# A change to a kernel

A Trainium2 kernel in Tile for eight cores. Each change is traced through the code before it is run; then its result is given, and at the end why.

## The inputs

From the reference program:

~~~python
kernel_name = 'mk_adj_preln_d1_adj_768_a9e594'
def setup_float32(seed: int = 0):
    np.random.seed(seed)
    _w = jnp.asarray
    def _rec_inputs():
        import jax
        import jax.numpy as jnp
        _gk = jax.random.key(0)
        x = -0.0004039 + 1 * jax.random.normal(jax.random.fold_in(_gk, 1), (128, 64, 768), jnp.float32)
        _a = jax.random.bernoulli(jax.random.fold_in(_gk, 2), 0.0625, (128, 64, 64))
        _a = jnp.logical_or(_a, jnp.swapaxes(_a, -1, -2))
        _a = jnp.logical_or(_a, jnp.eye(64, dtype=bool))
        _af = _a.astype(jnp.float32)
        adj = _af
        return x, adj
    x, adj = _rec_inputs()
    def _L0_gnn_setup():
        import jax, jax.numpy as jnp
        import numpy as np
        B, S, H, L = (32, 512, 768, 2)
        def _layer_norm(z, a, b, eps=0.001):
            mu = jnp.mean(z, axis=-1, keepdims=True)
            sigma = jnp.std(z, axis=-1, keepdims=True, ddof=1)
            return (z - mu) / (sigma + eps) * a + b
        key = jax.random.key(0)
        ks = jax.random.split(key, 6)
        hidden_state = jax.random.normal(ks[0], (B, S, H), dtype=jnp.float32)
        adjacency_matrix = (jax.random.uniform(ks[1], (B, S, S)) < 0.2).astype(jnp.float32)
        W_left = 0.05 * jax.random.normal(ks[2], (L, H, H), dtype=jnp.float32)
        W_right = 0.05 * jax.random.normal(ks[3], (L, H, H), dtype=jnp.float32)
        W_lin = 0.05 * jax.random.normal(ks[4], (L, H, H), dtype=jnp.float32)
        b_lin = jnp.zeros((L, H), dtype=jnp.float32)
        ln_a = jnp.ones((L, H), dtype=jnp.float32)
        ln_b = jnp.zeros((L, H), dtype=jnp.float32)
        return {'hidden_state': hidden_state, 'adjacency_matrix': adjacency_matrix, 'W_left': W_left, 'W_right': W_right, 'W_lin': W_lin, 'b_lin': b_lin, 'ln_a': ln_a, 'ln_b': ln_b}
    _L0_gnn_all = _L0_gnn_setup()
    _L0_gnn_in = {k: v for k, v in _L0_gnn_all.items() if k in ('W_left', 'W_right', 'W_lin', 'b_lin', 'ln_a', 'ln_b', )}
    del _L0_gnn_all
    return {
        "x": x,
        "adj": adj,
        "L0_gnn_W_left": _L0_gnn_in["W_left"],
        "L0_gnn_W_right": _L0_gnn_in["W_right"],
        "L0_gnn_W_lin": _L0_gnn_in["W_lin"],
        "L0_gnn_b_lin": _L0_gnn_in["b_lin"],
        "L0_gnn_ln_a": _L0_gnn_in["ln_a"],
        "L0_gnn_ln_b": _L0_gnn_in["ln_b"],
    }
def setup_inputs():
    return {k: jnp.asarray(v).astype(jnp.bfloat16) for k, v in setup_float32(0).items()}
~~~

## The kernel

This version passes the check below.

~~~python
import math
from contextlib import ExitStack
from concourse import bass, mybir
from concourse.libnrt import (
    PhysicalAddress,
    get_dma_mask_from_physical,
    logical_to_physical_core_id,
)
from concourse.masks import make_identity
BF = mybir.dt.bfloat16
F32 = mybir.dt.float32
ACT = mybir.ActivationFunctionType
ALU = mybir.AluOpType
P = 128
D = 768
KC = 6
S = 64
NT = 8
VIA_DRAM = {0, 1, 2, 3}
SPLIT_FROM = 5
N_WARM = 9
def input_shard_spec():
    s = ("core_a", "core_b", "hbm")
    return {"x": (s, None, None), "adj": (s, None, None)}
def kernel(tc, ins, outs):
    nc = tc.nc
    x = ins["x"][:, :, :].rearrange("b s d -> (b s) d").rearrange("(t p) d -> p t d", p=P)
    adj = ins["adj"]
    wl_d, wr_d, wn_d = (ins["L0_gnn_" + k] for k in ("W_left", "W_right", "W_lin"))
    b_d, a_d, lb_d = (ins["L0_gnn_" + k] for k in ("b_lin", "ln_a", "ln_b"))
    out_v = (
        outs[0][:, :, :]
        .rearrange("b s d -> (b s) d")
        .rearrange("(r t p) d -> p r t d", r=8, p=P)
    )
    temper = 1.0 / math.sqrt(D)
    with (
        tc.sbuf_pool(name="const", bufs=1) as cp,
        tc.sbuf_pool(name="work", bufs=2) as wp,
        tc.psum_pool(name="pbig", bufs=4) as pbig,
        tc.psum_pool(name="pq", bufs=3) as pq,
        tc.psum_pool(name="pu", bufs=1) as pu,
        tc.tile_pool(name="dram", bufs=1, space=bass.MemoryType.DRAM) as dp,
    ):
        warm = cp.tile([P, 2], F32, name="warm")
        nc.vector.memset(warm[:], 0.0)
        nc.scalar.activation(warm[:], warm[:], ACT.Exp)
        ident = cp.tile([P, P], BF, name="ident")
        make_identity(nc, ident[:])
        dummy = cp.tile([P, 512], BF, name="dummy")
        nc.vector.memset(dummy[:], 0.0)
        half = cp.tile([P, 1], F32, name="half")
        nhalf = cp.tile([P, 1], F32, name="nhalf")
        nc.gpsimd.memset(half[:], 0.5)
        nc.gpsimd.memset(nhalf[:], -0.5)
        xt = cp.tile([P, NT, D], BF, name="xt")
        wq = [cp.tile([P, 2, KC, D], BF, name=f"wq{l}") for l in range(2)]
        wt = [cp.tile([P, KC, D], BF, name=f"wt{l}") for l in range(2)]
        ws = [cp.tile([P, 2, 4, 3, 384], BF, name=f"ws{l}") for l in range(2)]
        def load_w(dst, src):
            nc.sync.dma_start(out=dst, in_=src.rearrange("(c p) h -> p c h", p=P))
        def load_wt(l):
            nc.sync.dma_start_transpose(out=wt[l][:], in_=wn_d[l])
        adj_t = cp.tile([P, 4, P], BF, name="adj_t")
        adj_n = cp.tile([P, NT, S], BF, name="adj_n")
        lnrow = cp.tile([2 * KC, P], BF, name="lnrow")
        bias_bc = cp.tile([P, 2, D], BF, name="bias_bc")
        a1_bc = cp.tile([P, D], BF, name="a1_bc")
        b1_bc = cp.tile([P, D], BF, name="b1_bc")
        def bcast(ap):
            return ap.unsqueeze(0).to_broadcast([P, D])
        for t in range(2):
            nc.sync.dma_start(out=xt[:, t, :], in_=x[:, t, :])
        load_w(wq[0][:, 0, :, :384], wl_d[0][:, :384])
        load_w(wq[0][:, 0, :, 384:], wl_d[0][:, 384:])
        load_w(wq[0][:, 1], wr_d[0])
        nc.sync.dma_start(out=xt[:, 2:4, :], in_=x[:, 2:4, :])
        adj_r = adj[:, :, :].rearrange("(a m) i j -> a i m j", a=2)
        adj_nr = adj[:, :, :].rearrange("(t a) j i -> a j t i", a=2)
        load_wt(0)
        for a in range(2):
            nc.sync.dma_start(
                out=adj_t[a * S : (a + 1) * S].rearrange("i g (b j) -> i (g b) j", b=2),
                in_=adj_r[a],
            )
        for a in range(2):
            nc.sync.dma_start(out=adj_n[a * S : (a + 1) * S], in_=adj_nr[a])
        nc.sync.dma_start(out=xt[:, 4:, :], in_=x[:, 4:, :])
        def first_stats(ts):
            res = []
            for t in ts:
                mv = wp.tile([P, 2], F32, name="mv0", bufs=4)
                st = wp.tile([P, 2, 6], F32, name="st0")
                for j in range(2):
                    nc.vector.bn_stats(st[:, j, :], xt[:, t, j * 384 : (j + 1) * 384])
                nc.vector.bn_aggr(mv[:], st[:])
                rs = wp.tile([P, 1], F32, name="rs0", bufs=4)
                nc.vector.tensor_scalar_add(rs[:], mv[:, 1:2], 1e-5)
                nc.gpsimd.tensor_tensor(rs[:], rs[:], nhalf[:], op=ALU.pow)
                res.append((t, mv, rs))
            return res
        def first_shift(stats):
            res = []
            for t, mv, rs in stats:
                nm = wp.tile([P, 1], F32, name="nm0", bufs=4)
                nc.vector.scalar_tensor_tensor(
                    nm[:], mv[:, 0:1], -1.0, rs[:], op0=ALU.mult, op1=ALU.mult
                )
                res.append((t, rs, nm))
            return res
        def first_relu(t, rs, nm):
            h = wp.tile([P, D], BF, name="h0", bufs=2)
            nc.scalar.activation(h[:], xt[:, t, :], ACT.Relu, bias=nm[:], scale=rs[:])
            return h
        def head_norms():
            mv = [wp.tile([P, 2], F32, name="mv0", bufs=4) for _ in range(2)]
            st = [wp.tile([P, 2, 6], F32, name="st0") for _ in range(2)]
            rs = [wp.tile([P, 1], F32, name="rs0", bufs=4) for _ in range(2)]
            h = [wp.tile([P, D], BF, name="h0", bufs=2) for _ in range(2)]
            dg = [wp.tile([P, P], BF, name="dg", bufs=2) for _ in range(2)]
            def bn(t, j):
                nc.vector.bn_stats(st[t][:, j, :], xt[:, t, j * 384 : (j + 1) * 384])
            def center(t):
                nc.vector.bn_aggr(mv[t][:], st[t][:])
                nc.vector.tensor_scalar_add(rs[t][:], mv[t][:, 1:2], 1e-5)
                nc.gpsimd.tensor_tensor(rs[t][:], rs[t][:], nhalf[:], op=ALU.pow)
                nc.vector.tensor_scalar(
                    h[t][:], xt[:, t, :], mv[t][:, 0:1], 0.0, op0=ALU.subtract, op1=ALU.max
                )
            def diag(t):
                nc.vector.tensor_scalar_mul(dg[t][:], ident[:], rs[t][:])
            bn(0, 0)
            bn(0, 1)
            center(0)
            bn(1, 0)
            diag(0)
            bn(1, 1)
            yield h[0], dg[0]
            center(1)
            diag(1)
            yield h[1], dg[1]
        def head_flip(h, dg, hT, pool, name):
            for i in range(3):
                c0 = 2 * i
                pt = pool.tile([P, 512], F32, name=name)
                for c in range(2):
                    nc.tensor.matmul(
                        pt[:, c * P : (c + 1) * P],
                        h[:, (c0 + c) * P : (c0 + c + 1) * P],
                        dg[:],
                        start=True,
                        stop=True,
                    )
                dst = hT[:, c0 : c0 + 2]
                src = pt[:, :256].rearrange("p (c t) -> p c t", c=2)
                if i == 1:
                    nc.vector.tensor_copy(dst, src)
                else:
                    nc.scalar.copy(dst, src)
        def dma_flip(h, hT):
            nc.sync.dma_start_transpose(out=hT, in_=h[:])
        adjT = cp.tile([P, NT, S], BF, name="adjT")
        mask = cp.tile([P, NT, 2, S], BF, name="mask")
        lnT = cp.tile([P, 2 * KC], F32, name="lnT")
        def masks():
            pt = pq.tile([P, 512], F32, name="q")[:].bitcast(BF)
            for g in range(4):
                nc.tensor.transpose(pt[:, g * P : (g + 1) * P], adj_t[:, g, :], ident[:])
            ln = pt[:, 4 * P : 4 * P + 2 * KC]
            nc.tensor.transpose(ln, lnrow[:], ident[: 2 * KC, : 2 * KC])
            nc.vector.tensor_copy(
                adjT[:].rearrange("p (a g) i -> p g a i", a=2),
                pt[:, : 4 * P].rearrange("p (g a i) -> p g a i", g=4, a=2),
            )
            nc.vector.tensor_copy(lnT[:], ln)
            for b in range(2):
                r = slice(b * S, (b + 1) * S)
                nc.gpsimd.affine_select(
                    out=mask[r, :, 1, :], in_=adjT[r], pattern=[[0, NT], [-1, S]],
                    compare_op=ALU.is_ge, fill=0.0, base=0, channel_multiplier=1,
                )
                nc.gpsimd.affine_select(
                    out=mask[r, :, 0, :], in_=adj_n[r], pattern=[[0, NT], [1, S]],
                    compare_op=ALU.is_gt, fill=0.0, base=0, channel_multiplier=-1,
                )
        cnt = {"hl": 0, "et": 0}
        def q_part(l, hT, ps, b, sides):
            v = ps[:].rearrange("p (m a s i) -> p m a s i", m=2, a=2, s=2)
            for s in sides:
                for m in range(2):
                    c = (2 * b + m) * P
                    for k in range(KC):
                        nc.tensor.matmul(
                            v[:, m, :, s, :],
                            wq[l][:, 1 - s, k, c : c + P],
                            hT[:, k, :].rearrange("p (a i) -> p a i", a=2),
                            start=k == 0,
                            stop=k == KC - 1,
                        )
        def q_evac(q, ps, b, dve=False):
            dst = q[:, b * 512 : (b + 1) * 512]
            if dve:
                nc.vector.tensor_copy(dst, ps[:])
            else:
                nc.scalar.copy(dst, ps[:])
        def q_bank(l, hT, q, b, dve=False):
            ps = pq.tile([P, 512], F32, name="q")
            q_part(l, hT, ps, b, (1, 0))
            q_evac(q, ps, b, dve)
        def weight_sum(l, w, i, k, eng):
            def blk(o, c):
                return wq[l][:, w, 3 * c + k, o * 384 : (o + 1) * 384]
            d = ws[l][:, w, :, k, :]
            a, b, op = (
                (blk(1, 0), blk(1, 1), ALU.add),
                (d[:, 0], blk(0, 0), ALU.subtract),
                (blk(0, 0), blk(1, 0), ALU.subtract),
                (blk(0, 1), d[:, 1], ALU.subtract),
            )[i]
            eng.tensor_tensor(d[:, i], a, b, op=op)
        def weight_sum_all(l, w, i, eng):
            v = wq[l][:, w].rearrange("p (c k) (o x) -> p o c k x", c=2, o=2)
            d = ws[l][:, w]
            a, b, op = (
                (v[:, 1, 0], v[:, 1, 1], ALU.add),
                (d[:, 0], v[:, 0, 0], ALU.subtract),
                (v[:, 0, 0], v[:, 1, 0], ALU.subtract),
                (v[:, 0, 1], d[:, 1], ALU.subtract),
            )[i]
            eng.tensor_tensor(d[:, i], a, b, op=op)
        def token_sums(hs, eng):
            tt = wp.tile([P, 4, 3, P], BF, name="tt", bufs=2)
            lo = [h[:, 0:3, :] for h in hs]
            hi = [h[:, 3:6, :] for h in hs]
            eng.tensor_tensor(tt[:, 0], lo[1], lo[0], op=ALU.subtract)
            eng.tensor_tensor(tt[:, 1], hi[1], tt[:, 0], op=ALU.subtract)
            eng.tensor_tensor(tt[:, 3], hi[0], tt[:, 1], op=ALU.subtract)
            eng.tensor_tensor(tt[:, 2], hi[1], lo[1], op=ALU.subtract)
            return tt
        class Wino:
            def __init__(self, l, w, hs, tt, qs, pool, name):
                self.l, self.w, self.hs, self.tt, self.qs = l, w, hs, tt, qs
                self.x, self.y, self.v = (
                    pool.tile([P, 512], F32, name=name)[:, :384] for _ in range(3)
                )
            def a(self, o, c):
                return wq[self.l][:, self.w, 3 * c : 3 * c + 3, o * 384 : (o + 1) * 384]
            def s(self, i):
                return ws[self.l][:, self.w, i]
            def b(self, c, t):
                return self.hs[t][:, 3 * c : 3 * c + 3, :]
            def mm(self, dst, a, b, first=True):
                for m in range(3):
                    for k in range(3):
                        nc.tensor.matmul(
                            dst[:, m * P : (m + 1) * P],
                            a[:, k, m * P : (m + 1) * P],
                            b[:, k, :],
                            start=first and m == 0 and k == 0,
                            stop=m == 2 and k == 2,
                            skip_group_check=not first,
                        )
            def put(self, o, t, a, b):
                dst = self.qs[t][:].rearrange("p (c a s i) -> p c a s i", c=KC, a=2, s=2)
                shape = dict(m=3, a=2)
                nc.vector.tensor_tensor(
                    dst[:, 3 * o : 3 * o + 3, :, 1 - self.w, :],
                    a.rearrange("p (m a i) -> p m a i", **shape),
                    b.rearrange("p (m a i) -> p m a i", **shape),
                    op=ALU.add,
                )
            def keep(self):
                kept = wp.tile([P, 384], F32, name="kept", bufs=4)
                nc.scalar.copy(kept[:], self.x)
                return kept[:]
            def p1(self):
                self.mm(self.x, self.a(0, 0), self.b(0, 0))
                self.u1 = self.keep()
            def p2(self):
                self.mm(self.y, self.a(0, 1), self.b(1, 0))
            def put11(self):
                self.put(0, 0, self.u1, self.y)
            def p4(self):
                self.mm(self.v, self.a(1, 1), self.tt[:, 3])
            def p6(self):
                self.mm(self.x, self.s(1), self.tt[:, 1], False)
            def keep2(self):
                self.u2 = self.keep()
            def p5(self):
                self.mm(self.y, self.s(0), self.tt[:, 0])
            def p7(self):
                self.mm(self.x, self.s(2), self.tt[:, 2], False)
                self.u3 = self.keep()
            def put2(self):
                self.put(1, 1, self.u3, self.y)
                self.put(1, 0, self.u3, self.v)
            def p3(self):
                self.mm(self.y, self.s(3), self.b(1, 1), False)
                self.put(0, 1, self.u2, self.y)
        def hlin_mm(l, hT, j, ks=range(KC), ps=None):
            if ps is None:
                ps = pbig.tile([P, 512], F32, name="big")
            for k in ks:
                nc.tensor.matmul(
                    ps[:, :384],
                    hT[:, k, :],
                    wt[l][:, k, j * 384 : (j + 1) * 384],
                    start=k == 0,
                    stop=k == KC - 1,
                )
            return ps
        def hlin_add(l, ps, ht, j):
            r = slice(j * 384, (j + 1) * 384)
            nc.vector.tensor_tensor(ht[:, r], ps[:, :384], bias_bc[:, l, r], op=ALU.add)
        def hlin_half(l, hT, ht, j):
            hlin_add(l, hlin_mm(l, hT, j), ht, j)
        def hlin_new():
            ht = hlins[cnt["hl"] % 4]
            cnt["hl"] += 1
            return ht
        def hlin_of(l, hT):
            ht = hlin_new()
            for j in range(2):
                hlin_half(l, hT, ht, j)
            return ht
        def u_of(ts, hTs, qs):
            for i in range(len(ts)):
                qv = qs[i][:].rearrange("p (k a c) -> p k a c", k=KC, a=2)
                for k in range(KC - 1, -1, -1):
                    for a in range(2):
                        for h in range(2):
                            r = slice(a * S + h * 32, a * S + h * 32 + 32)
                            c = slice(h * 32, h * 32 + 96)
                            nc.tensor.matmul(
                                up[r, i, c],
                                hTs[i][:, k, r],
                                qv[:, k, a, c],
                                start=k == KC - 1,
                                stop=k == 0,
                            )
            return up[:].rearrange("p t (s i) -> p t s i", s=2)
        def softmax_of(ts, up, between=None):
            e = exp_of(ts, up)
            if between:
                between()
            return weights_of(ts, e)
        def exp_of(ts, up):
            return exp_act(ts, exp_in(ts, up))
        def exp_in(ts, up):
            n = len(ts)
            um = wp.tile([P, 2, 2, S], F32, name="um")
            nc.vector.tensor_tensor(
                um[:, :n], up[:, :n], mask[:, ts[0] : ts[0] + n], op=ALU.mult
            )
            us = wp.tile([P, 2, S], F32, name="us")
            nc.vector.tensor_tensor(us[:, :n], um[:, :n, 0, :], um[:, :n, 1, :], op=ALU.add)
            return us
        def exp_act(ts, us):
            n = len(ts)
            e = wp.tile([P, 2, S], BF, name="e")
            nc.scalar.activation(e[:, :n], us[:, :n], ACT.Exp, scale=temper)
            return e
        def weights_of(ts, e):
            res = []
            for i in range(len(ts)):
                et = ets[cnt["et"] % NE]
                cnt["et"] += 1
                for a in range(2):
                    r = slice(a * S, (a + 1) * S)
                    nc.vector.tensor_tensor(
                        et[r, a * S : (a + 1) * S], e[r, i], adjT[r, ts[i]], op=ALU.mult
                    )
                res.append(et)
            return res
        def ctx_stats(et, hl):
            st = wp.tile([P, 2, 6], F32, name="st")
            mv = wp.tile([P, 2], F32, name="mv", bufs=4)
            sm = wp.tile([P, 1], F32, name="sm", bufs=4)
            sg = wp.tile([P, 1], F32, name="sg", bufs=4)
            pss = [None, None]
            for j in (1, 0):
                pss[j] = pbig.tile([P, 512], F32, name="big")
                nc.tensor.matmul(
                    pss[j][:, : 384 + j],
                    et[:],
                    hl[:, j * 384 : (j + 1) * 384 + j],
                    start=True,
                    stop=True,
                )
                nc.vector.bn_stats(st[:, j, :], pss[j][:, :384])
            nc.vector.bn_aggr(mv[:], st[:])
            nc.gpsimd.tensor_tensor(sg[:], mv[:, 1:2], half[:], op=ALU.pow)
            nc.vector.tensor_scalar(
                sm[:], pss[1][:, 384:385], 1e-10, 1e-3, op0=ALU.add, op1=ALU.mult
            )
            return pss, mv, sm, sg
        def ctx_scale(stt):
            pss, mv, sm, sg = stt
            nc.vector.scalar_tensor_tensor(
                sm[:], sg[:], math.sqrt(D / (D - 1)), sm[:], op0=ALU.mult, op1=ALU.add
            )
            rs = wp.tile([P, 1], F32, name="rs", bufs=4)
            nc.vector.reciprocal(rs[:], sm[:])
            return rs
        def ctx_shift(stt, rs):
            nm = wp.tile([P, 1], F32, name="nm", bufs=4)
            nc.vector.scalar_tensor_tensor(
                nm[:], stt[1][:, 0:1], -1.0, rs[:], op0=ALU.mult, op1=ALU.mult
            )
            return nm
        def ctx_scale_shift(stt):
            rs = ctx_scale(stt)
            return rs, ctx_shift(stt, rs)
        def ctx_norm(stt, rs, nm):
            nt = wp.tile([P, D], BF, name="n", bufs=4)
            for j in range(2):
                nc.scalar.activation(
                    nt[:, j * 384 : (j + 1) * 384], stt[0][j][:, :384], ACT.Identity,
                    bias=nm[:], scale=rs[:],
                )
            return nt
        def relu_ln(raw, hT2):
            for k in range(KC):
                nc.scalar.activation(
                    hT2[:, k, :], raw[:, k, :], ACT.Relu,
                    bias=lnT[:, KC + k : KC + k + 1], scale=lnT[:, k : k + 1],
                )
        def final_mul(nt):
            nc.vector.tensor_tensor(nt[:], nt[:], a1_bc[:], op=ALU.mult)
        def final_bias(nt, eng=nc.vector):
            eng.tensor_tensor(nt[:], nt[:], b1_bc[:], op=ALU.add)
        def final_add(t, nt):
            o = cp.tile([P, D], BF, name=f"o{t}")
            nc.vector.scalar_tensor_tensor(
                o[:], nt[:], 0.0, xt[:, t, :], op0=ALU.max, op1=ALU.add
            )
            return o[:]
        def final(t, nt):
            final_mul(nt)
            final_bias(nt)
            return final_add(t, nt)
        def fast_scale(stt, halves=(0, 1)):
            pss, mv = stt[0], stt[1]
            t1 = wp.tile([P, D], F32, name="fa", bufs=1)
            for j in halves:
                r = slice(j * 384, (j + 1) * 384)
                nc.vector.scalar_tensor_tensor(
                    t1[:, r], pss[j][:, :384], mv[:, 0:1], a1_bc[:, r],
                    op0=ALU.subtract, op1=ALU.mult,
                )
            return t1, ctx_scale(stt)
        def fast_out(t, t1, rs, c0, w):
            r = slice(c0, c0 + w)
            t2 = wp.tile([P, w], BF, name=f"fb{w}", bufs=2)
            o = cp.tile([P, w], BF, name=f"o{t}_{c0}")
            nc.vector.scalar_tensor_tensor(
                t2[:], t1[:, r], rs[:], b1_bc[:, r], op0=ALU.mult, op1=ALU.add
            )
            nc.vector.scalar_tensor_tensor(
                o[:], t2[:], 0.0, xt[:, t, r], op0=ALU.max, op1=ALU.add
            )
            return o[:]
        hT1 = [wp.tile([P, KC, 2 * P], BF, name="hT", bufs=6) for _ in range(4)]
        hT2 = [None] * 4
        def view(hTs, t):
            return hTs[t // 2][:, :, (t % 2) * P : (t % 2 + 1) * P]
        PIECES = [(t, 0, D) for t in range(NT - 1)] + [(NT - 1, 0, 384), (NT - 1, 384, 384)]
        rooms = [
            [wq[0][:].rearrange("p a k d -> p (a k d)"), 0],
            [ws[0][:].rearrange("p a i k d -> p (a i k d)"), 0],
            [wt[0][:].rearrange("p k d -> p (k d)"), 0],
        ]
        parts = []
        n_sems = 0
        for i, (t, _, w) in enumerate(PIECES):
            split = [(1, 3), (4, 4)] if t >= SPLIT_FROM else [(1, 7)]
            row = []
            for r0, nr in split:
                if t in VIA_DRAM:
                    slots = dp.tile([nr, P, w], BF, name=f"recv{i}_{r0}")[:]
                else:
                    for room in rooms:
                        if room[1] + nr * w <= room[0].shape[-1]:
                            break
                    slots = room[0][:, room[1] : room[1] + nr * w]
                    slots = slots.rearrange("p (r w) -> p r w", w=w)
                    room[1] += nr * w
                row.append((r0, nr, slots, n_sems))
                n_sems += 1
            parts.append(row)
        cell = {}
        def open_exchange(stack):
            cell["cc"] = stack.enter_context(
                tc.collective(
                    replica_groups=[list(range(8))],
                    shared_outs=[part[2] for row in parts for part in row],
                    sems=n_sems,
                )
            )
        def send(t, j, o):
            cc = cell["cc"]
            p = t + j
            _, c0, w = PIECES[p]
            via = t in VIA_DRAM
            for arm in tc.SwitchCoreId([mybir.EngineType.Pool, mybir.EngineType.SP], n=256):
                rank = arm.logical % 8
                root = logical_to_physical_core_id(arm.logical - rank, arm.node_id_4)
                if rank == 0:
                    nc.sync.dma_start(out=out_v[:, 0, t, c0 : c0 + w], in_=o)
                    for r0, nr, slots, sem in parts[p]:
                        total = 0
                        for r in range(r0, r0 + nr):
                            src = logical_to_physical_core_id(arm.logical + r, arm.node_id_4)
                            total += bin(get_dma_mask_from_physical(src % 128, root)).count("1")
                        cc.wait_entry_barrier(synchronizes=[slots])
                        cc.wait_inc(cc.sems[sem], total, acquire=[slots])
                        nc.sync.dma_start(
                            out=out_v[:, r0 : r0 + nr, t, c0 : c0 + w],
                            in_=slots.rearrange("r p f -> p r f") if via else slots,
                        )
                else:
                    pa = PhysicalAddress.from_phys(root)
                    r0, _, slots, sem = [q for q in parts[p] if q[0] <= rank][-1]
                    cc.remote_dma(
                        slots[rank - r0] if via else slots[:, rank - r0, :],
                        o,
                        remote_sem=cc.sems[sem],
                        pid=pa.pnc,
                        routing_id=pa.rid,
                        dma_engine_mask=get_dma_mask_from_physical(int(arm) % 128, root),
                    )
        def new_q():
            return wp.tile([P, 2 * KC * P], BF, name="q", bufs=4)
        with tc.manual_schedule(
            engines={
                mybir.EngineType.PE,
                mybir.EngineType.Pool,
                mybir.EngineType.DVE,
                mybir.EngineType.Activation,
                mybir.EngineType.SP,
            }
        ), ExitStack() as stack:
            up = pu.tile([P, 2, 2 * S], F32, name="u")
            nc.vector.memset(up[:], 0.0)
            pw = pbig.tile([P, 512], F32, name="big")
            for _ in range(N_WARM):
                nc.tensor.matmul(pw[:], dummy[:, :P], dummy[:], start=True, stop=True)
            heads = head_norms()
            NE = 4
            ets = [cp.tile([P, P], BF, name=f"et{i}") for i in range(NE)]
            hlins = [cp.tile([P, D + 1], BF, name=f"hl{i}") for i in range(4)]
            for t in ets:
                nc.gpsimd.memset(t[:], 0.0)
            for t in hlins:
                nc.gpsimd.memset(t[:, D : D + 1], 1.0)
            prev = stats = None
            todo = [[(w, i, k) for i in (0, 1, 3, 2) for k in range(3)] for w in range(2)]
            def jobs(n, w):
                for _ in range(n):
                    if todo[w]:
                        weight_sum(1, *todo[w].pop(0), (nc.gpsimd, nc.vector)[w])
            for ui in range(6):
                l, g = divmod(ui, 4)
                ts = [2 * g, 2 * g + 1]
                hs = [view(hT1 if l == 0 else hT2, t) for t in ts]
                qs = [new_q() for _ in ts]
                steps = []
                if ui == 0:
                    first = next(heads)
                    head_flip(*first, hs[0], pq, "q")
                    banks = [pq.tile([P, 512], F32, name="q") for _ in range(3)]
                    q_part(0, hs[0], banks[0], 0, (1,))
                    second = next(heads)
                    q_part(0, hs[0], banks[1], 1, (1,))
                    head_flip(*second, hs[1], pbig, "big")
                    q_part(0, hs[0], banks[2], 2, (1,))
                    nc.gpsimd.dma_start(out=bias_bc[:, 0, :], in_=bcast(b_d[0]))
                    nc.gpsimd.dma_start(out=lnrow[0:KC], in_=a_d[0].rearrange("(c p) -> c p", p=P))
                    nc.gpsimd.dma_start(out=lnrow[KC:], in_=lb_d[0].rearrange("(c p) -> c p", p=P))
                    banks += [pbig.tile([P, 512], F32, name="big") for _ in range(3)]
                    for b in range(3):
                        q_part(0, hs[1], banks[3 + b], b, (1,))
                    for b in range(6):
                        q_part(0, hs[b // 3], banks[b], b % 3, (0,))
                        q_evac(qs[b // 3], banks[b], b % 3)
                        if b == 1:
                            fs = first_stats([2, 3])
                    for f in first_shift(fs):
                        dma_flip(first_relu(*f), view(hT1, f[0]))
                    for i in (0, 1, 2):
                        weight_sum_all(0, 0, i, nc.vector)
                elif ui < 5:
                    left = Wino(l, 0, hs, tt, qs, pq, "q")
                    left.p1()
                    left.p2()
                    left.put11()
                    if ui == 1:
                        fs = first_stats([4, 5])
                        for k in range(3):
                            weight_sum(0, 1, 2, k, nc.gpsimd)
                    left.p4()
                    if stats:
                        nts = [ctx_norm(stats[0], sc[0], sh[0])]
                        us = exp_in(prev[1], uv)
                    else:
                        prev = (*prev[:2], weights_of(prev[1], e), prev[3])
                    if ui == 2:
                        fs += first_stats([7])
                    left.p6()
                    left.p5()
                    left.keep2()
                    if stats:
                        nts.append(ctx_norm(stats[1], sc[1], sh[1]))
                        e = exp_act(prev[1], us)
                        prev = (*prev[:2], weights_of(prev[1], e), prev[3])
                    right = Wino(l, 1, hs, tt, qs, pbig, "big")
                    right.p1()
                    right.p2()
                    right.put11()
                    if ui < 3:
                        fs = first_shift(fs)
                    left.p7()
                    left.put2()
                    if ui < 3:
                        for f in fs:
                            dma_flip(first_relu(*f), view(hT1, f[0]))
                    right.p4()
                    if ui == 1:
                        weight_sum_all(0, 1, 3, nc.vector)
                    else:
                        jobs(3, 1)
                    if stats:
                        raw = wp.tile([P, KC, 2 * P], BF, name="raw", bufs=1)
                        for k in range(2):
                            dma_flip(nts[k], raw[:, :, k * P : (k + 1) * P])
                    right.p6()
                    right.keep2()
                    right.p5()
                    left.p3()
                    if ui == 1:
                        fs = first_stats([6])
                        tt = token_sums([view(hT1, 4), view(hT1, 5)], nc.gpsimd)
                    else:
                        jobs(2, 0)
                    hl0 = hlin_new()
                    ps = hlin_mm(l, hs[0], 0)
                    hlin_add(l, ps, hl0, 0)
                    if 1 < ui < 4:
                        nxt = hT1 if ui < 3 else hT2
                        g = (ui + 1) % 4
                        tt = token_sums([view(nxt, 2 * g + k) for k in range(2)], nc.gpsimd)
                    right.p7()
                    ps = hlin_mm(l, hs[0], 1, ps=pq.tile([P, 512], F32, name="q"))
                    right.put2()
                    hlin_add(l, ps, hl0, 1)
                    right.p3()
                    if ui > 1:
                        jobs(3, 1)
                    hl1 = hlin_new()
                    ps = hlin_mm(l, hs[1], 0, ps=pq.tile([P, 512], F32, name="q"))
                    hlin_add(l, ps, hl1, 0)
                    stats = [ctx_stats(*p) for p in zip(prev[2], prev[3])]
                    jobs(4 if ui == 1 else 2, 0)
                    ps = hlin_mm(l, hs[1], 1, ps=pq.tile([P, 512], F32, name="q"))
                    hlin_add(l, ps, hl1, 1)
                    hls = [hl0, hl1]
                    if ui > 1:
                        hT2[ui - 2] = wp.tile([P, KC, 2 * P], BF, name="hT", bufs=6)
                        relu_ln(raw, hT2[ui - 2])
                    uv = u_of(ts, hs, qs)
                    sc, sh = zip(*[ctx_scale_shift(x_) for x_ in stats])
                    ets_ = None
                else:
                    us = exp_in(prev[1], uv)
                    nts = [ctx_norm(stats[0], sc[0], sh[0])]
                    e = exp_act(prev[1], us)
                    prev = (*prev[:2], weights_of(prev[1], e), prev[3])
                    nts.append(ctx_norm(stats[1], sc[1], sh[1]))
                    for step in range(6):
                        q_bank(l, hs[step // 3], qs[step // 3], step % 3, False)
                        if step == 0:
                            raw = wp.tile([P, KC, 2 * P], BF, name="raw", bufs=1)
                            for k in range(2):
                                dma_flip(nts[k], raw[:, :, k * P : (k + 1) * P])
                        if step == 1:
                            stats = [ctx_stats(*p) for p in zip(prev[2], prev[3])]
                            sc, sh = zip(*[ctx_scale_shift(x_) for x_ in stats])
                        if step == 3:
                            nts = [ctx_norm(*p) for p in zip(stats, sc, sh)]
                            open_exchange(stack)
                            for k in range(2):
                                final_mul(nts[k])
                                final_bias(nts[k])
                            send(prev[1][0], 0, final_add(prev[1][0], nts[0]))
                if ui == 0:
                    load_w(wq[1][:, 0], wl_d[1])
                    load_w(wq[1][:, 1], wr_d[1])
                if ui == 1:
                    load_wt(1)
                if ui == 2:
                    nc.gpsimd.dma_start(out=bias_bc[:, 1, :], in_=bcast(b_d[1]))
                    nc.gpsimd.dma_start(out=a1_bc[:], in_=bcast(a_d[1]))
                    nc.gpsimd.dma_start(out=b1_bc[:], in_=bcast(lb_d[1]))
                if ui == 0:
                    hl0 = hlin_new()
                    for j in range(2):
                        hlin_half(0, hs[0], hl0, j)
                        if j == 0:
                            masks()
                        weight_sum_all(0, 1, j, nc.vector)
                    for k in range(3):
                        weight_sum(0, 0, 3, k, nc.gpsimd)
                    uv = u_of(ts, hs, qs)
                    us = exp_in(ts, uv)
                    hl1 = hlin_new()
                    hls = [hl0, hl1]
                    hlin_half(0, hs[1], hl1, 0)
                    tt = token_sums([view(hT1, 2), view(hT1, 3)], nc.vector)
                    hlin_half(0, hs[1], hl1, 1)
                    e = exp_act(ts, us)
                    ets_ = None
                elif ui == 5:
                    hls = [hlin_of(l, hs[0])]
                    uv = u_of(ts, hs, qs)
                    send(prev[1][1], 0, final_add(prev[1][1], nts[1]))
                    ets_ = softmax_of(ts, uv)
                    hls.append(hlin_of(l, hs[1]))
                    hT2[3] = wp.tile([P, KC, 2 * P], BF, name="hT", bufs=6)
                    relu_ln(raw, hT2[3])
                prev = (l, ts, ets_, hls)
            pend = list(zip(prev[1], prev[2], prev[3]))
            late = []
            for t in range(4, NT):
                h = view(hT2, t)
                q = new_q()
                hl = hlin_new()
                q_bank(1, h, q, 0)
                stats = [ctx_stats(et, hl_) for _, et, hl_ in pend]
                for args in late:
                    send(*args)
                late = []
                if t == NT - 1:
                    f6 = fast_scale(stats[0])
                    q_bank(1, h, q, 1)
                    send(6, 0, fast_out(6, *f6, 0, D))
                    q_bank(1, h, q, 2)
                    ps1 = hlin_mm(1, h, 1, range(3))
                    uv = u_of([t], [h], [q])
                    hlin_mm(1, h, 1, range(3, KC), ps1)
                    ps0 = hlin_mm(1, h, 0)
                    ets_ = softmax_of([t], uv, lambda: hlin_add(1, ps1, hl, 1))
                    hlin_add(1, ps0, hl, 0)
                else:
                    sc, sh = zip(*[ctx_scale_shift(x_) for x_ in stats])
                    q_bank(1, h, q, 1)
                    if len(pend) > 1:
                        nt = ctx_norm(stats[0], sc[0], sh[0])
                        q_bank(1, h, q, 2)
                    else:
                        q_bank(1, h, q, 2)
                        nt = ctx_norm(stats[0], sc[0], sh[0])
                    ps0 = hlin_mm(1, h, 0)
                    uv = u_of([t], [h], [q])
                    hlin_add(1, ps0, hl, 0)
                    def between():
                        final_mul(nt)
                        final_bias(nt)
                    ets_ = softmax_of([t], uv, between)
                    hlin_half(1, h, hl, 1)
                    send(pend[0][0], 0, final_add(pend[0][0], nt))
                    if len(pend) > 1:
                        nt = ctx_norm(stats[1], sc[1], sh[1])
                        late.append((pend[1][0], 0, final(pend[1][0], nt)))
                pend = [(t, ets_[0], hl)]
            s7 = ctx_stats(pend[0][1], pend[0][2])
            t1, rs = fast_scale(s7, (0,))
            nm = ctx_shift(s7, rs)
            n1 = wp.tile([P, 384], BF, name="n1", bufs=1)
            nc.scalar.activation(n1[:], s7[0][1][:, :384], ACT.Identity, bias=nm[:], scale=rs[:])
            send(7, 0, fast_out(7, t1, rs, 0, 384))
            r = slice(384, D)
            nc.vector.tensor_tensor(n1[:], n1[:], a1_bc[:, r], op=ALU.mult)
            nc.vector.tensor_tensor(n1[:], n1[:], b1_bc[:, r], op=ALU.add)
            o = cp.tile([P, 384], BF, name="o7_1")
            nc.vector.scalar_tensor_tensor(
                o[:], n1[:], 0.0, xt[:, 7, r], op0=ALU.max, op1=ALU.add
            )
            send(7, 1, o[:])
~~~

## The check

Each version is built for the chip and then run in the instruction-level simulator with its race detector on. The run must end, and the outputs must be finite and agree with the reference within bounds. A version can fail by a data race, a semaphore race, a deadlock, NaN or inf, wrong values, a read of memory that it has not written, or a refusal by the build. The simulator fills memory that was never written with NaN and refuses most reads of bytes that still belong to an earlier tile. Tile gives a tile its slot at its first write; tiles of one tag take their slots in the order in which the code first writes them, while other ready work may be reordered; a deadlock over slots is found when the kernel is built.

## Change 1, to the kernel above

~~~diff
--- before.py
+++ after.py
@@ -412,7 +412,7 @@
             rs = ctx_scale(stt)
             return rs, ctx_shift(stt, rs)
         def ctx_norm(stt, rs, nm):
-            nt = wp.tile([P, D], BF, name="n", bufs=4)
+            nt = wp.tile([P, D], BF, name="n", bufs=5)
             for j in range(2):
                 nc.scalar.activation(
                     nt[:, j * 384 : (j + 1) * 384], stt[0][j][:, :384], ACT.Identity,
@@ -434,6 +434,12 @@
             nc.vector.scalar_tensor_tensor(
                 o[:], nt[:], 0.0, xt[:, t, :], op0=ALU.max, op1=ALU.add
             )
+            return o[:]
+        def final_relu(nt):
+            nc.scalar.activation(nt[:], nt[:], ACT.Relu)
+        def final_sum(t, nt):
+            o = cp.tile([P, D], BF, name=f"o{t}")
+            nc.vector.tensor_tensor(o[:], nt[:], xt[:, t, :], op=ALU.add)
             return o[:]
         def final(t, nt):
             final_mul(nt)
@@ -589,7 +595,7 @@
                         dma_flip(first_relu(*f), view(hT1, f[0]))
                     for i in (0, 1, 2):
                         weight_sum_all(0, 0, i, nc.vector)
-                elif ui < 5:
+                else:
                     left = Wino(l, 0, hs, tt, qs, pq, "q")
                     left.p1()
                     left.p2()
@@ -645,7 +651,7 @@
                     hl0 = hlin_new()
                     ps = hlin_mm(l, hs[0], 0)
                     hlin_add(l, ps, hl0, 0)
-                    if 1 < ui < 4:
+                    if 1 < ui < 5:
                         nxt = hT1 if ui < 3 else hT2
                         g = (ui + 1) % 4
                         tt = token_sums([view(nxt, 2 * g + k) for k in range(2)], nc.gpsimd)
@@ -661,6 +667,8 @@
                     hlin_add(l, ps, hl1, 0)
                     stats = [ctx_stats(*p) for p in zip(prev[2], prev[3])]
                     jobs(4 if ui == 1 else 2, 0)
+                    if ui == 5:
+                        open_exchange(stack)
                     ps = hlin_mm(l, hs[1], 1, ps=pq.tile([P, 512], F32, name="q"))
                     hlin_add(l, ps, hl1, 1)
                     hls = [hl0, hl1]
@@ -670,28 +678,6 @@
                     uv = u_of(ts, hs, qs)
                     sc, sh = zip(*[ctx_scale_shift(x_) for x_ in stats])
                     ets_ = None
-                else:
-                    us = exp_in(prev[1], uv)
-                    nts = [ctx_norm(stats[0], sc[0], sh[0])]
-                    e = exp_act(prev[1], us)
-                    prev = (*prev[:2], weights_of(prev[1], e), prev[3])
-                    nts.append(ctx_norm(stats[1], sc[1], sh[1]))
-                    for step in range(6):
-                        q_bank(l, hs[step // 3], qs[step // 3], step % 3, False)
-                        if step == 0:
-                            raw = wp.tile([P, KC, 2 * P], BF, name="raw", bufs=1)
-                            for k in range(2):
-                                dma_flip(nts[k], raw[:, :, k * P : (k + 1) * P])
-                        if step == 1:
-                            stats = [ctx_stats(*p) for p in zip(prev[2], prev[3])]
-                            sc, sh = zip(*[ctx_scale_shift(x_) for x_ in stats])
-                        if step == 3:
-                            nts = [ctx_norm(*p) for p in zip(stats, sc, sh)]
-                            open_exchange(stack)
-                            for k in range(2):
-                                final_mul(nts[k])
-                                final_bias(nts[k])
-                            send(prev[1][0], 0, final_add(prev[1][0], nts[0]))
                 if ui == 0:
                     load_w(wq[1][:, 0], wl_d[1])
                     load_w(wq[1][:, 1], wr_d[1])
@@ -719,26 +705,43 @@
                     hlin_half(0, hs[1], hl1, 1)
                     e = exp_act(ts, us)
                     ets_ = None
-                elif ui == 5:
-                    hls = [hlin_of(l, hs[0])]
-                    uv = u_of(ts, hs, qs)
-                    send(prev[1][1], 0, final_add(prev[1][1], nts[1]))
-                    ets_ = softmax_of(ts, uv)
-                    hls.append(hlin_of(l, hs[1]))
-                    hT2[3] = wp.tile([P, KC, 2 * P], BF, name="hT", bufs=6)
-                    relu_ln(raw, hT2[3])
                 prev = (l, ts, ets_, hls)
-            pend = list(zip(prev[1], prev[2], prev[3]))
-            late = []
-            for t in range(4, NT):
+            h = view(hT2, 4)
+            q = new_q()
+            hl = hlin_new()
+            q_bank(1, h, q, 0)
+            nts = [ctx_norm(stats[0], sc[0], sh[0])]
+            us = exp_in(prev[1], uv)
+            e = exp_act(prev[1], us)
+            nts.append(ctx_norm(stats[1], sc[1], sh[1]))
+            prev = (*prev[:2], weights_of(prev[1], e), prev[3])
+            final_mul(nts[0])
+            q_bank(1, h, q, 1)
+            final_bias(nts[0])
+            final_relu(nts[0])
+            stats = [ctx_stats(*p) for p in zip(prev[2], prev[3])]
+            q_bank(1, h, q, 2)
+            send(0, 0, final_sum(0, nts[0]))
+            ps0 = hlin_mm(1, h, 0, ps=pq.tile([P, 512], F32, name="q"))
+            sc, sh = zip(*[ctx_scale_shift(x_) for x_ in stats])
+            uv = u_of([4], [h], [q])
+            hlin_add(1, ps0, hl, 0)
+            nts.append(ctx_norm(stats[0], sc[0], sh[0]))
+            ets_ = softmax_of([4], uv, lambda: final_mul(nts[1]))
+            nts.append(ctx_norm(stats[1], sc[1], sh[1]))
+            ps1 = hlin_mm(1, h, 1, ps=pq.tile([P, 512], F32, name="q"))
+            hlin_add(1, ps1, hl, 1)
+            final_bias(nts[1])
+            final_relu(nts[1])
+            send(1, 0, final_sum(1, nts[1]))
+            pend = [(4, ets_[0], hl)]
+            wait = [(2, nts[2]), (3, nts[3])]
+            for t in range(5, NT):
                 h = view(hT2, t)
                 q = new_q()
                 hl = hlin_new()
                 q_bank(1, h, q, 0)
                 stats = [ctx_stats(et, hl_) for _, et, hl_ in pend]
-                for args in late:
-                    send(*args)
-                late = []
                 if t == NT - 1:
                     f6 = fast_scale(stats[0])
                     q_bank(1, h, q, 1)
@@ -751,26 +754,25 @@
                     ets_ = softmax_of([t], uv, lambda: hlin_add(1, ps1, hl, 1))
                     hlin_add(1, ps0, hl, 0)
                 else:
-                    sc, sh = zip(*[ctx_scale_shift(x_) for x_ in stats])
+                    sc1, sh1 = ctx_scale_shift(stats[0])
                     q_bank(1, h, q, 1)
-                    if len(pend) > 1:
-                        nt = ctx_norm(stats[0], sc[0], sh[0])
-                        q_bank(1, h, q, 2)
-                    else:
-                        q_bank(1, h, q, 2)
-                        nt = ctx_norm(stats[0], sc[0], sh[0])
-                    ps0 = hlin_mm(1, h, 0)
+                    t0, nt = wait.pop(0)
+                    final_mul(nt)
+                    final_bias(nt)
+                    final_relu(nt)
+                    q_bank(1, h, q, 2)
+                    wait.append((pend[0][0], ctx_norm(stats[0], sc1, sh1)))
+                    ps0 = hlin_mm(1, h, 0, ps=pq.tile([P, 512], F32, name="q"))
+                    send(t0, 0, final_sum(t0, nt))
                     uv = u_of([t], [h], [q])
                     hlin_add(1, ps0, hl, 0)
-                    def between():
-                        final_mul(nt)
-                        final_bias(nt)
-                    ets_ = softmax_of([t], uv, between)
-                    hlin_half(1, h, hl, 1)
-                    send(pend[0][0], 0, final_add(pend[0][0], nt))
-                    if len(pend) > 1:
-                        nt = ctx_norm(stats[1], sc[1], sh[1])
-                        late.append((pend[1][0], 0, final(pend[1][0], nt)))
+                    t1, nt = wait.pop(0)
+                    ets_ = softmax_of([t], uv, lambda: final_mul(nt))
+                    ps1 = hlin_mm(1, h, 1, ps=pq.tile([P, 512], F32, name="q"))
+                    hlin_add(1, ps1, hl, 1)
+                    final_bias(nt)
+                    final_relu(nt)
+                    send(t1, 0, final_sum(t1, nt))
                 pend = [(t, ets_[0], hl)]
             s7 = ctx_stats(pend[0][1], pend[0][2])
             t1, rs = fast_scale(s7, (0,))
~~~

### Trace

1. Hunks in the diff's order.
- `ctx_norm`: tag "n" goes from 4 to 5 slots, each [P, 768] BF.
- New `final_relu` (ScalarE, in place on "n") and `final_sum` (VectorE, writes `o{t}`, reads `xt`).
- `elif ui < 5` becomes `else`: unit 5 (l=1, tiles 2,3) runs through `Wino`, using `ws[1]`, `wq[1]`, tags "kept", "q", "big".
- `token_sums` guard becomes `1 < ui < 5`: tag "tt", reads `hT2`.
- `open_exchange` moves to unit 5 after `ctx_stats`.
- The old unit 5 branch and its `elif ui == 5` tail are removed.
- Tile 4 is peeled out of the loop with sends 0 and 1; `wait` holds tiles 2 and 3.
- The loop runs t=5..7; tiles are popped from `wait`; `hlin_mm` takes a `pq` bank.

2. Are the unit 5 weight sums written? `todo[w]` has 4*3 = 12 jobs. For w=1: unit 1 has `weight_sum_all`; unit 2 runs 3+3, unit 3 runs 3+3, total 12. For w=0: unit 1 runs 4, unit 2 runs 2+2, unit 3 runs 2+2, total 12. The order (0,1,3,2) keeps i=0 before i=1 before i=3, so `d[:,0]` and `d[:,1]` exist when read. Every `ws[1]` block exists before unit 4, hence before unit 5.

3. Is `tt` in unit 5 the right pair? In unit 3, g = 4 % 4 = 0 gives tiles 0,1 of `hT2`, used by unit 4. In unit 4, g = 5 % 4 = 1 gives `view(hT2, 2)` and `view(hT2, 3)`, both in `hT2[1]`. That tile was filled by `relu_ln(raw, hT2[ui - 2])` in unit 3. Unit 5 has `ts = [2, 3]`, so `hs` is the same `hT2[1]`. With two "tt" slots, the sum in unit 4 takes the slot of unit 3's tile, whose last readers are unit 3's `right.p7` matmuls, earlier in PE order. The old code had no such sum; the widened guard supplies it.

4. Does anything from the removed branch go missing?
- Layer-0 norms of tiles 6,7: the `if stats:` part of unit 5 makes them, and `dma_flip(nts[k], raw...)` flips them.
- `hT2[3]`: `hT2[ui - 2]` at ui=5 is index 3.
- Weights of tiles 0,1: `weights_of(prev[1], e)` with prev of unit 4.
- Statistics of tiles 0,1: `stats = [ctx_stats(...)]`, then `sc, sh` after `u_of`.
- Weights of tiles 2,3: `ets_ = None` in unit 5, but the code after the loop does `exp_in(prev[1], uv)`, `exp_act`, `weights_of` with `prev[1] = [2, 3]`.
Nothing is lost.

5. Does each tile leave once, with its own data? After the loop `nts` is [n0, n1, n2, n3], the last two from the second `stats`. Sends 0 and 1 use n0 and n1. `wait = [(2, nts[2]), (3, nts[3])]`.
- t=5: pop 2; append (4, norm); pop 3.
- t=6: pop 4; append (5, norm); pop 5; `wait` is empty.
- t=7: `fast_scale(stats[0])` handles 6, then `s7` handles 7.
Each of n0 to n5 gets mul, bias, relu and sum once. The lambda reads `nt` during the call, after the second pop, so it is bound correctly. `t1` is rebound as a number, then by `fast_scale` before `fast_out(7, ...)`.

6. Rotating fixed buffers. Units 0 to 5 take 12 `hlins` and 12 `ets`. Unit 4 uses indices 0,1; unit 5 uses 2,3; tiles 4 to 7 use 0,1,2,3. Tile 4 rewrites `hlins[0]` and `ets[0]`, last read by `ctx_stats` in unit 5. Tile 6 rewrites index 2, read by the second `stats` before it. Accesses are program-ordered and tracked through the tiles. Off-diagonal zeros and column D stay intact.

7. Could "big" deadlock? Four banks. In unit 5, `Wino` right holds 3 and the first `hlin_mm` holds 1; `right.p3` and the adds precede `ctx_stats`, which takes all four. They stay held until the two `ctx_norm` calls after the loop. Between them PE needs only "q" banks (`q_bank`, hlin with `ps=pq.tile`) and `up`. ScalarE order is evac 0, norm 0, exp, norm 1; exp waits on VectorE's `exp_in`, which waits on unit 5's `u_of`, already ahead on PE. The next `ctx_stats` therefore gets its banks, and norms 2,3 free them before t=5. At t=7 two banks are for stats and two for hlin.

8. Could "q" (three PSUM banks) block? In unit 5, left's x, v and y are released by `keep`, `put2` and `p3`; the three hlin banks follow in the order units 1 to 4 already use. After the loop each is drained by an add or evac ahead of the third successor. ScalarE does evac 1, relu 0, evac 2; relu 0 waits for VectorE `final_bias`, which waits only for norm 0. No cycle arises.

9. "n" slots. Sequence from unit 5: b0, b1, n0 to n5. n3 takes b0's slot, n4 takes b1's, both read last by `dma_flip`; n5 takes n0's, read last by `final_sum(0, ...)`. All readers precede. Tag "hT" has six slots: `hT2[3]` is the eighth tile and takes `hT1[1]`, dead since unit 1's reads.

10. SBUF space. Constants come to about 137,000 B, work tags with five "n" slots to about 70,700 B; about 207,700 B against about 212,800 B leaves about 5 KB.

11. PSUM `up`. `u_of([4])` writes `up[:, 0]` after `exp_in` read it; that VectorE read is in the tracked history of `up`. Unwritten triangles keep the memset zeros and the mask removes others.

12. Does the moved `open_exchange` expose live bytes? Slots lie in `wq[0]`, `ws[0]`, `wt[0]` and DRAM. Their last compute readers are in unit 3, where l=0; unit 5 uses index 1. The last DMA transposes (`raw`) are traced before the opening, as before. Send order stays 0 to 7, so rank 0's SP waits match the peers' order, and no compute load or flip follows on SP. The collective's inner code is not printed.

13. New operands. `final_relu` is a bf16 SBUF ScalarE op; the Trainium skill's "ScalarE: Activation LUTs" lists relu in every table set, so Exp's set stays valid. `final_sum` reads two full-partition SBUF tiles in one quadrant. Relu then add equals the old max then add. Winograd for tiles 2,3 of layer 1 has the same rounding as unit 4 already has for tiles 0,1.

14. No fault survives. The riskiest new access is unit 5's read of `tt`; the guard `1 < ui < 5` with `g = (ui + 1) % 4` closes it. Next is holding four "big" banks across the loop's end, closed by `ps=pq.tile(...)` and the two `ctx_norm` calls. Residual risk lies in unseen collective code and in tolerance. The forecast is a pass.

Verdict before the run: it passes the check (chance of passing: 87 in 100).

### Result

The version passed the check.

## Why change 1 passed

A near version failed with a data race:

~~~text
   bass_rust.RaceCondition: Serialization hazard on a cycle of cores: each core sends the next a remote DMA, all can be in flight at once, and on each core one crossbar transpose can be in flight together with the DMA that arrives and the one it sends.
   core 0 > core 1: I-1901 (complete once core 1's semaphore $255 >= 16); core 1's transpose I-1927 (complete once core 1's semaphore $122 >= 64)
   core 1 > core 0: I-1901 (complete once core 0's semaphore $255 >= 14); core 0's transpose I-1927 (complete once core 0's semaphore $122 >= 64)
~~~

From that version to this one:

~~~diff
--- before.py
+++ after.py
@@ -624,6 +624,4 @@
                     right.p2()
                     right.put11()
-                    if ui == 5:
-                        open_exchange(stack)
                     if ui < 3:
                         fs = first_shift(fs)
@@ -670,4 +668,6 @@
                     stats = [ctx_stats(*p) for p in zip(prev[2], prev[3])]
                     jobs(4 if ui == 1 else 2, 0)
+                    if ui == 5:
+                        open_exchange(stack)
                     ps = hlin_mm(l, hs[1], 1, ps=pq.tile([P, 512], F32, name="q"))
                     hlin_add(l, ps, hl1, 1)
~~~

The change could most easily have broken at the place of `open_exchange(stack)` in unit 5. That unit still issues crossbar transposes on SP, `dma_flip(nts[k], raw[:, :, k * P : (k + 1) * P])`, after `right.p4()`. The passing version opens after `stats = [ctx_stats(*p) ...]` and `jobs(...)`, so both flips come first in the code and no transpose follows.

The near version opened right after `right.put11()`, ahead of the flips. Its message pairs I-1901, a remote write between cores 0 and 1 in each direction, with the transpose I-1927 on each core. I-1901 is likely the opening's own signal: in `send`, rank 0 only declares waits and stores, so core 0 sends no tile.

The deciding rule stands in the message and in the Trainium skill's "Debugging Trainium Hangs": cores must not write to each other in a cycle while each has a transpose in flight. The order that the opening gets after earlier transposes comes from Tile, whose code is not printed; the pass shows that it sufficed for the checker. A chip was not run.

The former kernel was protected in the same way: flips at `step == 0`, opening at `step == 3`.

The trace in hindsight. The forecast was right. Step 12 decided it with "The last DMA transposes (`raw`) are traced before the opening" and "no compute load or flip follows on SP". It did not name the cycle of cores as the hazard, and step 14 ranked the `tt` read as the riskiest access instead.

Step 8 is false in "which waits only for norm 0": `final_bias` also stands behind `weights_of(prev[1], e)` on VectorE, which needs the exp. That exp is ahead of relu 0 on ScalarE, so there is still no cycle.

The recount confirms 12 jobs per side, the five "n" slots, and about 137,000 B plus 70,700 B. Step 12 rested on unprinted collective code. The result settles that doubt for the checker, and the tolerance doubt of step 14.

To carry over. When a change moves the opening of a cross-core exchange, list every DMA transpose traced after it, and check that none can be in flight while cores signal or send to each other, counting the opening's own signals.
